# A change to a kernel

A Trainium2 kernel in raw Bass. Each change is traced through the code before it is run; then its result is given, and at the end why.

## The inputs

From the reference program:

~~~python
kernel_name = 'mk_adaln_ffn_d4_seqx_r8_746b77'
~~~

The reference program's inputs, by name, type and shape:

~~~text
x: float32 [64, 32, 512]
itok_B_8_3872: int32 [64]
itok_B_1_14: int32 [64]
itok_B_0_7: int32 [64]
itok_B_9_3973: int32 [64]
L0_cond_log_dt: float32 [32]
L0_cond_C: float32 [32, 64, 2]
L0_cond_log_A_real: float32 [32, 64]
L0_cond_A_imag: float32 [32, 64]
L0_cond_D: float32 [32]
L0_ffn_weight_fp8: float8_e4m3fn [512, 512]
L0_ffn_weight_scale: float32 [1]
L1_cond_weight: float32 [16, 512, 512]
L1_ffn_w1: float32 [1376, 512]
L1_ffn_w2: float32 [1376, 512]
L1_ffn_w3: float32 [512, 1376]
L2_cond_W: float32 [512, 512]
L2_cond_Wr: float32 [8, 512]
L2_cond_A: float32 [8, 16, 512]
L2_cond_B: float32 [8, 512, 16]
L2_ffn_Wq: float32 [64, 512]
L2_ffn_Wr: float32 [48, 64]
L2_ffn_aux_keys: float32 [128, 64]
L2_ffn_aux_values: float32 [128, 512]
L2_ffn_Wvd: float32 [32, 512]
L2_ffn_Wvu: float32 [512, 32]
L2_ffn_Wu1: float32 [128, 512]
L2_ffn_bu1: float32 [128]
L2_ffn_Wu2: float32 [1, 128]
L2_ffn_bu2: float32 [1]
L2_ffn_gate_w1: float32 []
L2_ffn_gate_bias: float32 []
L2_ffn_log_rel: float32 [128]
L3_cond_conv_w: float32 [1, 1, 5]
L3_ffn_W: float32 [512, 512]
L3_ffn_b: float32 [512]
L3_ffn_A: float32 [512, 32]
L3_ffn_Bmat: float32 [32, 512]
L3_ffn_LiMEs: float32 [8, 32]
~~~

## The kernel

This version passes the check below. Parts that the changes do not touch are left out, as marked.

~~~python
import numpy as np
import concourse.bass as bass
from concourse import mybir
from contextlib import ExitStack
f32 = mybir.dt.float32
f16 = mybir.dt.float16
bf16 = mybir.dt.bfloat16
i32 = mybir.dt.int32
u8 = mybir.dt.uint8
u16 = mybir.dt.uint16
ALU = mybir.AluOpType
ACT = mybir.ActivationFunctionType
AX = mybir.AxisListType
P = 128
NB, S, D = 64, 32, 512
TOK = NB * S
DC = D // P
TB = 4
TW = TOK // TB
# ... lines 20 to 25 left out
GH = 2
HG = S // GH
ADAPT = 16
GB = 4
GX = 3
GA = 3
NGR = (NB + ADAPT * (GB - 1)) // GB
# ... lines 33 to 39 left out
HALF = 1408
SENT = 6
CMULT = LC + LA
# ... lines 43 to 50 left out
ROUND = float(1.5 * 2 ** 23)
# ... lines 52 to 59 left out
C_MUL = C_ID + P
C_IOTA = C_MUL + CMULT
# ... lines 62 to 64 left out
C_COLS = C_BND + len(BOUNDS)
# ... lines 66 to 76 left out
def build(nc, A, out):
    ctx = ExitStack()
    with ctx:
        def sb(name, shape, dt=f32):
            return ctx.enter_context(nc.sbuf_tensor(name, shape, dt))
        ps = ctx.enter_context(nc.psum_tensor("ps", [P, 8, 512], f32))
        kpad = nc.dram_tensor("kpad", [S, KROW], f32, kind="Internal")
        xkeep = nc.dram_tensor("xkeep", [P, DC, TOK], f32, kind="Internal")
        X = sb("X", [P, DC, TOK])
        Yp = sb("Yp", [P, DC * TOK + GB * S])
        Up = sb("Up", [P, DC, TOK + (GB - 1) * S])
        yf = Yp[:, 0:DC * TOK]
        Y = yf.rearrange("p (c n) -> p c n", c=DC)
# ... lines 90 to 99 left out
        w3f = W3T[:, :, :].rearrange("p a b -> p (a b)")
# ... lines 101 to 104 left out
        cst = sb("cst", [P, C_COLS])
# ... lines 106 to 121 left out
        HQ = S // 4
        ksb = w2f[:, n0:n0 + HQ * LC].rearrange("p (h m) -> p h m", h=HQ)
        kdk = w2f[:, n0 + HQ * LC:n0 + 2 * HQ * LC].rearrange("p (h m) -> p h m", h=HQ)
        n0 += 2 * HQ * LC
        sm = w2f[:, n0:n0 + 32 * S].rearrange("p (k h) -> p k h", h=S)
        zpad = w3f[0:S, 5120:5120 + PAD]
        strips = [T[:, i, :, :] for i in range(2)] + [
# ... lines 129 to 135 stand in the diff
        leni = sb("leni", [P, 2, NB], i32)
        lenf = sb("lenf", [P, 2, NB])
        mnat = sb("mnat", [P, DC, NB])
        idc_i = sb("idc_i", [NB, 1], i32)
        idr_i = sb("idr_i", [NB, NB], i32)
        idc = sb("idc", [NB, 1])
        keyc = sb("keyc", [NB, 1])
# ... lines 143 to 145 left out
        oneh = sb("oneh", [NB, NB + ADAPT + 1])
        cnt = sb("cnt", [1, 4, ADAPT])
        gmat = sb("gmat", [1, NGR, ADAPT])
        gord = sb("gord", [1, ADAPT + 1 + NGR])
        order = sb("order", [1, NB + ADAPT + 1 + NGR], i32)
        NWS, WSINC = 4, [16, 16, 32, 16]
# ... lines 152 to 280 left out
        ysm = w3f[hi64, 3072:3072 + 4 * 40].rearrange("p (a b) -> p a b", a=4)
        l3w = w3f[:, 3584:5632].rearrange("p (c o) -> p c o", c=DC)
        yd = yf[hi64, 0:TOK]
        G = yf[:, TOK:2 * TOK]
        tmp = [yf[:, 2 * TOK + i * TW:2 * TOK + (i + 1) * TW] for i in range(2)]
        zq = yf[:, 0:TOK]
        results = [region[:, i * TW:(i + 1) * TW] for region, k in
                   ((w1f, 4), (tf, 4), (rawf, 4), (yf[:, 3 * TOK + 2 * TW:], 2), (vf, 2)) for i in range(k)]
        zg = yf[0:2 * E, 3 * TOK:3 * TOK + TOK // 2]
        var = sb("var", [P, TT, 2])
        lv = sb("lv", [P, TT])
        lvs = sb("lvs", [P, 2])
        lrn = sb("lrn", [P, TT])
# ... lines 294 to 300 stand in the diff
                p_prep a_v1 p_v2 p_lg d_gl a_ge d_gate p_ha a_ha p_gx d_hg p_c2 a_c2 g_xc
                p_tr d_st p_q a_q p_gup a_gu p_lr a_lr p_sc d_am a_pr a_lv p_lv a_sg d_un a_gt
                d_pn p_pt a_pt p_aux d_x3 p_za a_zt d_yd d_ys a_yg d_gex p_gb a_g d_zg p_sl d_mx g_mx d_lg3 a_e3 d_th a_mk
                d_w3 p_wt a_wt p_pm d_zp p_o d_o""".split():
            s[n] = ctx.enter_context(nc.semaphore(n))
        block = ctx.enter_context(nc.Block())
        UNITS = [(1, c) for c in range(NH)] + [(3, q) for q in range(4)]
# ... lines 308 to 322 stand in the diff
        K_UP = [AD_LAST - (-(W12 - AD_LAST) * (n + 1) // UP_A) if n < UP_A else
                min(W12 - (-(PARTS - W12) * (n + 1 - UP_A) // UP_B), PARTS) for n in range(TB * NH)]
        assert K_UP[-1] == PARTS and K_AD[-1] == AD_LAST
        W3_FIRST = NH
        def normed(eng, u):
            if u == 0:
                eng.wait_ge(s["g_nrm"], 1)
# ... lines 330 to 335 stand in the diff
            return range(K[i - 1] if i else first, K[i])
        def units_between(a, b):
            return [u for u in range(NU) if a < LEV * (u + 1) <= b]
        def turns_ffn0(n):
            return units_between(K_FFN0[n - 3] if n >= 3 else 0, K_FFN0[n - 2]) if n >= 2 else []
        def turns_ad(a):
            return units_between(K_AD[a - 3] if a >= 3 else K_FFN0[-1], K_AD[a - 2]) if a >= 2 else []
        def turns_up(n):
            late = units_between(K_AD[-2], PARTS)
            at = {u: next(i for i in range(TB * NH) if K_UP[i] >= LEV * (u + 1)) + (1 if u >= NU - 2 else 2) for u in late}
            return [u for u in late if min(at[u], TB * NH - 1) == n]
        def unit_shape(u):
            return (HCH[UNITS[u][1]], 2 * D) if UNITS[u][0] == 1 else (P, HALF)
# ... lines 349 to 352 left out
        def quant_dests(u):
            kind, c = UNITS[u]
# ... lines 355 to 383 left out
        def tok(tb):
            return slice(tb * TW, (tb + 1) * TW)
# ... lines 386 to 388 left out
        def _(sp):
            halves = [slice(half * MODES, (half + 1) * MODES) for half in range(2)]
            sp.dma_start(sm[:, 0, :], A["log_dt"].partition_broadcast(P)).then_inc(s["l_s4"], 16)
            for r in halves:
                sp.dma_start(sm[r, 1, :], A["log_A_real"]).then_inc(s["l_s4"], 16)
                sp.dma_start(sm[r, 2, :], A["A_imag"]).then_inc(s["l_s4"], 16)
            sp.dma_start(cst[:, :], A["const"]).then_inc(s["l_cst"], 16)
            for r in halves:
                sp.dma_start(sm[r, 3, :], A["C_re"]).then_inc(s["l_s5"], 16)
                sp.dma_start(sm[r, 4, :], A["C_im"]).then_inc(s["l_s5"], 16)
            sp.dma_start(leni[:, 0, :], A["len0"].partition_broadcast(P)).then_inc(s["l_len"], 16)
            sp.dma_start(leni[:, 1, :], A["len3"].partition_broadcast(P)).then_inc(s["l_len"], 16)
            sp.dma_start(w0u, A["w0"].bitcast(u8).rearrange("(c p) o -> p c o", p=P)).then_inc(s["l_w0"], 16)
            sp.dma_start(wsc[:, :], A["w0scale"].partition_broadcast(P)).then_inc(s["l_w0"], 16)
            sp.wait_ge(s["g_dsk"], 1)
            for q in range(4):
                sp.dma_start(sm[q * 32:q * 32 + 1, 5, 0:HQ], A["Dskip"][q * HQ:(q + 1) * HQ].rearrange("(a h) -> a h", a=1)
                             ).then_inc(s["l_dsk"], 16)
            for c in range(DC):
                sp.dma_start(uc[:, c, :], A["xconv"][c]).then_inc(s["l_u"], 16)
            def load_unit(u):
                kind, c = UNITS[u]
                if u >= 2:
                    sp.wait_ge(s["m_ready"], 15 * (u - 1))
                    sp.wait_ge(s[f"l_raw{u % 2}"], 32 * (u // 2))
                slot = raw[:, u % 2, :]
                got = s[f"l_raw{u % 2}"]
                if kind == 1:
                    h = HCH[c]
                    sp.dma_start(slot[0:h, 0:D], A["w1"][c * P:c * P + h, :]).then_inc(got, 16)
                    sp.dma_start(slot[0:h, D:2 * D], A["w2"][c * P:c * P + h, :]).then_inc(got, 16)
                else:
                    g, q = c // 2, c % 2
                    o = q * (2 * HID - HALF)
                    for k in range(2):
                        cols = slice(k * HALF // 2, (k + 1) * HALF // 2)
                        sp.dma_start(slot[:, cols], A["w3"][g * P:(g + 1) * P, o + cols.start:o + cols.stop]
                                     ).then_inc(got, 16)
            load_unit(0)
            sp.dma_start(X[:, :, :], A["xT"].rearrange("(c p) n -> p c n", p=P)).then_inc(s["l_x"], 16)
            kv = kpad.ap()
            sp.wait_ge(s["d_zp0"], 1)
            sp.dma_start(kv[:, 0:PAD], zpad).then_inc(s["l_kpz"], 16)
# ... lines 432 to 435 left out
            sp.wait_ge(s["l_kpz"], 16)
            for g in range(HG):
                if g >= NS:
                    sp.wait_ge(s["p_conv"], g - NS + 1)
                    sp.wait_ge(s[f"l_strip{g % NS}"], 16 * (g // NS))
                if g * GH % HQ == 0:
# ... lines 442 to 454 stand in the diff
                if w == 2:
                    sp.dma_start(w3f[:, 2 * DC * D:2 * DC * D + (DC - 1) * D].rearrange("p (c o) -> p c o", c=DC - 1),
                                 A["wa"][a][0:(DC - 1) * P, :].rearrange("(c p) o -> p c o", p=P)).then_inc(s["l_wa2"], 16)
                    sp.dma_start(wb, A["wa"][a][(DC - 1) * P:, :]).then_inc(s["l_wa2"], 16)
                else:
                    dst = wd if w == 0 else w3f[:, DC * D:2 * DC * D] if w == 1 else w3f[:, 0:DC * D]
                    sp.dma_start(dst.rearrange("p (c o) -> p c o", c=DC),
                                 A["wa"][a].rearrange("(c p) o -> p c o", p=P)).then_inc(s[f"l_wa{w}"], 16)
            sp.wait_ge(s["p_conv"], HG)
            sp.wait_ge(s["d_w0"], 1)
            for a in range(NWS - 1):
                load_adapter(a)
# ... lines 467 to 473 stand in the diff
                        load_unit(u + 2)
                    sp.wait_ge(s["d_ord"], 1)
                    sp.wait_ge(s["p_ffn0"], TB * DC)
                else:
                    done = sp.value_load(order[0:1, NB + a - NWS + 1:NB + a - NWS + 2], min_val=0, max_val=NGR)
# ... lines 479 to 486 stand in the diff
            for u in units_between(K_AD[-1 - NWS], PARTS):
                if u + 2 < NU:
                    load_unit(u + 2)
            sp.wait_ge(s["m_ready"], 15 * NU)
            for dst, name in ((l2a, "l2a"), (l2u, "wu1"), (l2q, "wq"), (wvd, "wvd")):
                sp.dma_start(dst, A[name].rearrange("(c p) o -> p c o", p=P)).then_inc(s["l_late"], 16)
            sp.dma_start(l2b, A["l2b"]).then_inc(s["l_late"], 16)
            sp.wait_ge(s["p_qt"], QB[NU])
            sp.wait_ge(s["p_gu"], TB * NH)
            sp.dma_start(l2w, A["l2w"].rearrange("(c p) o -> p c o", p=P)).then_inc(s["l_late"], 16)
            sp.dma_start(avT, A["avT"].rearrange("(c p) o -> p c o", p=P)).then_inc(s["l_prep"], 16)
            sp.dma_start(wvu, A["wvu"]).then_inc(s["l_prep"], 16)
            sp.dma_start(aT, A["l3aT"]).then_inc(s["l_prep"], 16)
            sp.wait_ge(s["p_down"], done_step(1, "1", OH - 1))
            sp.wait_ge(s["d_mix"], MIX["T1", 1])
            sp.wait_ge(s["l_keep"], 16 * TB)
            for tb in range(TB):
                sp.dma_start(X[:, :, tok(tb)], xkeep.ap()[:, :, tok(tb)]).then_inc(s["l_back"], 16)
            sp.wait_ge(s["p_down"], done_step(1, "5", OH - 1))
            sp.dma_start(wz[:, :, ZA:YM], A["l3a"].rearrange("(c p) o -> p c o", p=P)).then_inc(s["l_l3"], 16)
# ... lines 507 to 510 left out
            sp.dma_start(l3w, A["l3w"].rearrange("(c p) o -> p c o", p=P)).then_inc(s["l_l3w"], 16)
            sp.wait_ge(s["a_zt"], TB)
            sp.wait_ge(s["d_ys"], 1)
            for oc in range(DC):
                sp.dma_start(zq[oc * RANK:(oc + 1) * RANK, :], zt[ZA:YM, :]).then_inc(s["l_zq"], 16)
            for n in range(TB * DC):
                tb, oc = n // DC, n % DC
                sp.wait_ge(s["d_o"], n + 1)
                sp.dma_start(out[oc * P:(oc + 1) * P, tok(tb)], results[n]).then_inc(s["l_out"], 16)
            sp.wait_ge(s["l_out"], 16 * TB * DC)
        @block.gpsimd
        def _(pool):
            nc.gpsimd.memset(sm[:, 5, :], 0.0).then_inc(s["g_dsk"], 1)
            nc.gpsimd.memset(kdk, 0.0).then_inc(s["g_dsk"], 1)
            pool.dma_start(idc_i[:, :], A["ids"].rearrange("(n a) -> n a", a=1)).then_inc(s["l_ids"], 16)
            pool.dma_start(idr_i[:, :], A["ids"].partition_broadcast(NB)).then_inc(s["l_ids"], 16)
# ... lines 527 to 540 left out
                src = A["lang"][q]
                pool.dma_start(lan_i[q * S:(q + 1) * S, :], src.partition_broadcast(S)).then_inc(s["l_sml"], 16)
            pool.wait_ge(s["l_dsk"], 64)
            pool.wait_ge(s["g_dsk"], 2)
            nc.gpsimd.tensor_copy(kdk[:, :, 0], sm[:, 5, 0:HQ]).then_inc(s["g_dsk"], 1)
            h, w = unit_shape(0)
            pool.wait_ge(s["d_rmx"], 1)
# ... lines 548 to 553 stand in the diff
            pool.wait_ge(s["d_x1"], TB * DC)
            pool.sem_inc(s["g_xs"], g0 - GB + 1)
            for i, b in enumerate(first):
                pool.tensor_copy(Y[:, :, (g0 + i) * S:(g0 + i + 1) * S], X[:, :, bass.ds(b * S, S)]).then_inc(s["g_xs"], 1)
            with pool.Fori((g0 + 14) // 4, NB // 4) as t:
                bs = [pool.value_load(order[0:1, bass.ds(t * 4 + i, 1)], min_val=0, max_val=NB - 1) for i in range(4)]
                for i, b in enumerate(bs):
                    pool.tensor_copy(Y[:, :, bass.ds(t * (4 * S) + i * S, S)], X[:, :, bass.ds(b * S, S)]).then_inc(s["g_xs"], 1)
            nc.gpsimd.memset(Yp[:, DC * TOK:], 0.0).then_inc(s["g_xs"], GB)
            pool.wait_ge(s["l_back"], 16 * TB)
            for tb in range(TB - 2):
                pool.wait_ge(s["d_mix"], MIX["C21" if tb == 0 else "C12", 0, OH - 1])
                with pool.Fori(0, TW // S // 4) as t:
                    bs = [pool.value_load(order[0:1, bass.ds(t * 4 + (tb * (TW // S) + i), 1)], min_val=0, max_val=NB - 1)
                          for i in range(4)]
                    for i, b in enumerate(bs):
                        pool.tensor_tensor(X[:, :, bass.ds(b * S, S)], X[:, :, bass.ds(b * S, S)],
                                           fo[tb][:, :, bass.ds(t * (4 * S) + i * S, S)], ALU.add
                                           ).then_inc(s["g_x2"], 1)
            pool.wait_ge(s["p_down"], done_step(1, "5", OH - 1))
            nc.gpsimd.memset(wz[:, :, 2 * E:ZA], 0.0).then_inc(s["g_pad"], 1)
# ... lines 575 to 583 left out
        def _(act):
# ... lines 585 to 592 left out
            def level(m):
                u, i = divmod(m, LEV)
                h, w = unit_shape(u)
                normed(act, u)
                if m >= 2:
                    act.wait_ge(s["m_used"], m - 1)
                nc.scalar.activation(above[0:h, m % 2, 0:w], raw[0:h, u % 2, 0:w], ACT.Relu,
                                     scale=STEEP, bias=cst[0:h, C_BND + i:C_BND + i + 1]).then_inc(s["m_ready"], 1)
            def evac_quant(u):
                for m, pairs in enumerate(quant_dests(u)):
                    act.wait_ge(s["p_qt"], QB[u] + m + 1)
# ... lines 604 to 626 stand in the diff
                lo, hi = bounds[a:a + 2]
                with act.If(lo < hi), act.Fori(lo, hi) as g:
                    t = act.value_load(order[0:1, bass.ds(g + (NB + ADAPT + 1), 1)], min_val=0, max_val=NB - 1)
                    act.wait_ge(s["p_ad"], g + 2)
                    act.wait_ge(s["ad_out"], g + NG)
                    act.activation(Up[:, :, bass.ds(t * S, GB * S)],
                                   gslot[:, bass.ds(g % NG, 1), :, :].rearrange("p a c n -> p (a c) n"),
                                   ACT.Copy).then_inc(s["ad_out"], 1)
                for u in turns_ad(a):
                    evac_quant(u)
            def layer1_out(p):
                for o in range(OH):
                    act.wait_ge(s["p_down"], done_step(p, "1", o))
                    if p:
                        act.wait_ge(s["d_mix"], MIX["U3", p - 1, o])
                    nc.scalar.activation(u1[o], ps[:, BANK1["1"] + o, :], ACT.Copy).then_inc(s["a_out1"], 1)
                for o in range(OH):
                    act.wait_ge(s["p_c10"], OH * p + o + 1)
                    if p:
                        act.wait_ge(s["d_mix"], MIX["T4", p])
                    nc.scalar.activation(fo[2 * p + 1][:, OH + o, :], ps[:, BANK1["c"] + o, :], ACT.Copy).then_inc(s["a_out1"], 1)
# ... lines 648 to 666 left out
            act.wait_ge(s["m_used"], 15 * NU)
            nc.scalar.activation(v1, ps[0:VB, 5, 0:NSLOT], ACT.Copy).then_inc(s["a_v1"], 1)
            nc.scalar.activation(rk, ps[0:RDIM, 4, 0:NSLOT], ACT.Copy, scale=float(RDIM ** -0.5)).then_inc(s["a_rk"], 1)
            nc.scalar.activation(wrn, ps[0:RDIM, 4, NSLOT:NSLOT + BOT], ACT.Copy).then_inc(s["a_rk"], 1)
            act.wait_ge(s["p_w16"], 1)
            nc.scalar.activation(wz[:, :, E:2 * E], ps[:, 6, 0:DC * E].rearrange("p (c e) -> p c e", c=DC),
                                 ACT.Copy).then_inc(s["a_w16"], 1)
            act.wait_ge(s["p_v2"], 1)
            nc.scalar.activation(v2, ps[:, 7, :], ACT.Copy).then_inc(s["a_v2"], 1)
            nc.scalar.activation(v2T, ps[:, 5, :].rearrange("p (c k) -> p c k", c=DC), ACT.Copy).then_inc(s["a_v2"], 1)
            act.wait_ge(s["p_rke"], 1)
            nc.scalar.activation(kk[0:BOT, 0:NSLOT], ps[0:BOT, 4, 256:256 + NSLOT], ACT.Copy).then_inc(s["a_kk"], 1)
            act.wait_ge(s["d_x2"], NB)
            act.wait_ge(s["g_x2"], NB // 2)
            def logits(tb):
                act.wait_ge(s["p_lgt"], tb + 1)
                if tb:
                    act.wait_ge(s["p_lg"], tb)
                nc.scalar.activation(lgT, ps[:, 1, 0:P], ACT.Copy).then_inc(s["a_lgt"], 1)
# ... lines 686 to 725 left out
            def turned(tb):
                act.wait_ge(s["p_pt"], tb + 1)
                nc.scalar.activation(PT[:, tok(tb)], ps[:, 4 + tb % 2, :], ACT.Copy).then_inc(s["a_pt"], 1)
            def slices(tb):
                act.wait_ge(s["p_za"], tb + 1)
                nc.scalar.activation(zt[:, tok(tb)], ps[0:YM, tb, :], ACT.Copy).then_inc(s["a_zt"], 1)
# ... lines 732 to 739 left out
            for tb in range(TB):
                act.wait_ge(s["p_gb"], tb + 1)
                nc.scalar.activation(G[:, tok(tb)], ps[:, tb % 2, :], ACT.Copy).then_inc(s["a_g"], 1)
# ... lines 743 to 746 left out
            for k in range(2):
                act.wait_ge(s["p_wt"], k + 1)
                nc.scalar.activation(wT[:, k * 512:(k + 1) * 512], ps[0:E, k, :], ACT.Copy).then_inc(s["a_wt"], 1)
        @block.tensor
        def _(pe):
            def mm(o, l, r, start, stop, **kw):
                return nc.tensor.matmul(o, l, r, start=start, stop=stop, **kw)
            pe.wait_ge(s["d_pp"], 1)
            pe.wait_ge(s["d_kz"], 1)
# ... lines 756 to 760 left out
            pe.wait_ge(s["l_cst"], 16)
# ... lines 762 to 764 left out
            mm(ps[0:1, 5, NB:NB + ADAPT + 1], ones[0:NB, 0:1], oneh[:, NB:], True, True).then_inc(s["p_ord"], 1)
            def turn_unit(u):
                kind, c = UNITS[u]
                pe.wait_ge(s["d_dq"], u + 1)
                n = QB[u]
                acc = acc_of(u)
                groups = []
                if kind == 1:
                    h = HCH[c]
                    for m in range(2):
                        groups.append([(ps[:, QBANK[n + m], k * P:k * P + h],
                                        acc[0:h, m * D + k * P:m * D + (k + 1) * P], h) for k in range(DC)])
                else:
                    o = (c % 2) * (HALF - HID)
                    for m, c0 in enumerate(range(0, NH, 4)):
                        groups.append([(ps[0:HCH[i], QBANK[n + m], (i - c0) * P:(i - c0 + 1) * P],
                                        acc[:, o + i * P:o + i * P + HCH[i]], P) for i in range(c0, min(c0 + 4, NH))])
                for m, group in enumerate(groups):
                    if free_bank(n + m):
                        pe.wait_ge(s["a_qt"], free_bank(n + m))
                    elif n + m < 2:
                        pe.wait_ge(s["d_k"], 1)
                    else:
                        pe.wait_ge(s["d_x1"], TB * DC)
                    for dst, src, h in group:
# ... lines 790 to 826 stand in the diff
                lo, hi = bounds[a:a + 2]
                pe.wait_ge(s[f"l_wa{a % NWS}"], WSINC[a % NWS] * (a // NWS + 1))
                with pe.If(lo < hi), pe.Fori(lo, hi) as g:
                    t = pe.value_load(order[0:1, bass.ds(g + (NB + ADAPT + 1), 1)], min_val=0, max_val=NB - 1)
                    pe.wait_ge(s["d_xs"], GX)
                    pe.wait_ge(s["a_xs"], GA)
                    pe.wait_ge(s["ad_out"], g + 1)
                    pe.wait_ge(s["g_xs"], t + 1)
                    for oc in range(DC):
                        for c in range(DC):
                            last = mm(gslot[:, bass.ds(g % NG, 1), oc, :].rearrange("p a n -> p (a n)"),
                                      WS[a % NWS][c][:, oc * P:(oc + 1) * P],
                                      Yp[:, bass.ds(t * S + c * TOK, GB * S)], c == 0, c == DC - 1)
# ... lines 840 to 865 left out
            def step(p, kind, o):
# ... lines 867 to 869 left out
                if kind == "1":
                    if p:
                        pe.wait_ge(s["d_mix"], MIX["U2", p - 1, o])
                    pe.wait_ge(s["d_h"], 1 + max(UPS.index((lo, c)) for c in range(NH)))
                    terms = [(A11[:, k, oc], H[lo, k]) for k in range(KH)]
                elif kind == "2":
                    if p:
                        pe.wait_ge(s["a_out1"], out_done("C10", p - 1, o))
                    terms = [(A12[:, k, oc], H[lo, KH + k]) for k in range(KH)]
                    rest = (oc, lo)
                elif kind == "6":
                    if p:
                        pe.wait_ge(s["d_mix"], MIX["C21", p - 1, o])
                    pe.wait_ge(s["d_mix"], MIX["T2", p])
                    terms = [(S2[:, k, oc], T2[k]) for k in range(KH)]
                elif kind == "3":
                    pe.wait_ge(s["d_mix"], MIX["C12", p - 1, o] if p else MIX["S4"])
                    pe.wait_ge(s["d_h"], 1 + max(UPS.index((hi, c)) for c in range(NH)))
# ... lines 888 to 906 left out
                if rest:
                    cols, tb = rest
# ... lines 909 to 1139 left out
        def _(dve):
            V = nc.vector
            count = [0]
            def link(ins):
                count[0] += 1
                ins.then_inc(s["v_step"], 1)
                dve.wait_ge(s["v_step"], count[0])
            def tt(o, a, b, op):
                link(V.tensor_tensor(o, a, b, op))
            def ts(o, a, x, y, op0, op1):
                link(V.tensor_scalar(o, a, x, y, op0, op1))
            def stt(o, a, x, b, op0, op1):
                link(V.scalar_tensor_tensor(out=o, in0=a, scalar=x, in1=b, op0=op0, op1=op1))
# ... lines 1153 to 1179 left out
            f_, n_ = sl_[8], sl_[13]
# ... lines 1181 to 1235 left out
            dve.wait_ge(s["g_dsk"], 3)
            V.tensor_tensor(ksb, ps[:, 6, 0:HQ * LC].rearrange("p (h c) -> p h c", c=LC), kdk, ALU.add).then_inc(s["d_k"], 1)
            dve.wait_ge(s["l_ids"], 32)
# ... lines 1239 to 1249 left out
            def start_unit(u):
                h, w = unit_shape(u)
                nb = w // BLK
                dve.wait_ge(s[f"l_raw{u % 2}"], 32 * (u // 2 + 1))
                r = raw[0:h, u % 2, 0:w].rearrange("p (n k) -> p n k", k=BLK)
                am_ = amax[0:h, u % 2, 0:nb]
                if u == 1:
                    normed(dve, 0)
                link(V.tensor_reduce(am_, r, AX.X, ALU.max, apply_absolute_value=True))
                link(V.tensor_scalar(rmax[0:h, 0:nb], am_, 0.0, None, ALU.is_equal))
                tt(rmax[0:h, 0:nb], rmax[0:h, 0:nb], am_, ALU.add)
                V.reciprocal(rmax[0:h, 0:nb], rmax[0:h, 0:nb]).then_inc(s["d_rmx"], 1)
                dve.wait_ge(s["d_rmx"], u + 1)
                if u == 0:
                    return
                V.tensor_tensor(r, r, rmax[0:h, 0:nb].unsqueeze(2).to_broadcast([h, nb, BLK]), ALU.mult
                                ).then_inc(s["d_nrm"], 1)
                normed(dve, u)
            def level(m):
                u, i = divmod(m, LEV)
                h, w = unit_shape(u)
                ac = acc_of(u)[0:h, 0:w]
                if m == LEV:
                    for q in range(4):
                        dve.wait_ge(s[f"l_kp{q}"], 16)
                if i == 0 and banks_before(u):
                    dve.wait_ge(s["p_qt"], banks_before(u))
                if i == 5 and u + 1 < NU:
                    start_unit(u + 1)
                dve.wait_ge(s["m_ready"], m + 1)
                src = above[0:h, m % 2, 0:w]
                if i == 0:
                    V.tensor_scalar(ac, src, float(STEPS[0]), float(NF4[0]), ALU.min, ALU.add
                                    ).then_inc(s["m_used"], 1)
                else:
                    V.scalar_tensor_tensor(out=ac, in0=src, scalar=float(STEPS[i]), in1=ac,
                                           op0=ALU.min, op1=ALU.add).then_inc(s["m_used"], 1)
                dve.wait_ge(s["m_used"], m + 1)
                if i == LEV - 1:
                    nb = w // BLK
                    acb = ac.rearrange("p (n k) -> p n k", k=BLK)
                    V.tensor_tensor(acb, acb, amax[0:h, u % 2, 0:nb].unsqueeze(2).to_broadcast([h, nb, BLK]), ALU.mult
                                    ).then_inc(s["d_dq"], 1)
# ... lines 1293 to 1350 stand in the diff
            dve.wait_ge(s["d_conv"], HG)
            for c in range(DC):
                link(V.tensor_scalar(mnat[:, c, :], lenf[:, 1, :], cst[:, C_L + c:C_L + c + 1], None, ALU.is_gt))
            for a in range(ADAPT):
                for k in parts_of(K_AD, a, K_FFN0[-1]):
                    level(k)
            def hidden(n):
# ... lines 1358 to 1361 left out
                if n == X_FIRST:
                    dve.wait_ge(s["l_keep"], 16 * TB)
                    dve.wait_ge(s["a_xs"], GA)
                    dve.wait_ge(s["g_xs"], NB - GB + 1)
# ... lines 1366 to 1396 left out
            def mix(o, a, b, op):
                V.tensor_tensor(o, a, b, op).then_inc(s["d_mix"], 1)
            def sums1(p):
# ... lines 1400 to 1404 left out
                dve.wait_ge(s["d_mix"], MIX["T1", p])
# ... lines 1406 to 1410 left out
            def sums4(p):
                dve.wait_ge(s["p_down"], done_step(p, "2", OH - 1))
                dve.wait_ge(s["d_mix"], MIX["T2", p])
# ... lines 1414 to 1483 left out
            V.tensor_scalar(akT[0:BOT, :], akT[0:BOT, :], float(BOT ** -0.5), None, ALU.mult).then_inc(s["d_ak"], 1)
# ... lines 1485 to 1505 left out
            V.tensor_copy(wz[:, :, YM:], mnat[:, :, :]).then_inc(s["d_wz"], 1)
            dve.wait_ge(s["l_l3w"], 16)
            V.tensor_copy(wz[:, :, 0:E], l3w[:, :, 0:E]).then_inc(s["d_wz"], 1)
# ... lines 1509 to 1670 left out
~~~

## The check

Each version is built for the chip and then run in the instruction-level simulator with its race detector on. The run must end, and the outputs must be finite and agree with the reference within bounds. A version can fail by a data race, a semaphore race, a deadlock, NaN or inf, wrong values, a read of memory that it has not written, or a refusal by the build. The simulator fills memory that was never written with NaN and refuses most reads of bytes that still belong to an earlier tile.

## Change 1, to the kernel above

~~~diff
--- before.py
+++ after.py
@@ -129,7 +129,10 @@
             w3f[:, 2048 + i * GH * D:2048 + (i + 1) * GH * D].rearrange("p (k l) -> p k l", k=GH) for i in range(3)]
         NS = len(strips)
         w0u = w1f[:, 4992:5504].bitcast(u8).rearrange("p (c o) -> p c o", c=DC)
-        w0 = w3f[:, 0:2048].rearrange("p (c o) -> p c o", c=DC)
+        w0 = w3f[:, 0:DC * D // 2].bitcast(bf16).rearrange("p (c o) -> p c o", c=DC)
+        stage = [yf[:, 6144 + i * TW:6144 + (i + 1) * TW] for i in range(4)]
+        pieces = [[yf[:, (q * 3 + j) * 1024:(q * 3 + j + 1) * 1024].bitcast(bf16).rearrange("p (c n) -> p c n", c=DC)
+                   for j in range(3)] for q in range(2)]
         h16a = acc[:, 0:1024].bitcast(u16).rearrange("p (c o) -> p c o", c=DC)
         h16b = raw[:, 1, 0:1024].bitcast(u16).rearrange("p (c o) -> p c o", c=DC)
         wsc = sb("wsc", [P, 1])
@@ -294,7 +297,7 @@
         den = sb("den", [P, TT])
         gq = sb("gq", [P, 6, TT])
         s = {}
-        for n in """l_zq g_xs a_xs d_nrm m_ready m_used g_nrm d_xs p_w16 a_rk a_v2 p_rke a_kk g_pad d_wz p_va a_va p_lgt a_lgt l_l3 a_w16 d_w16 d_ak d_rmx g_x2 l_cst l_s4 l_s5 l_w0 l_u l_x l_len l_ids l_kpz l_kp0 l_kp1 l_kp2 l_kp3 l_dsk g_dsk d_kz l_keep l_back l_strip0 l_strip1 l_strip2 l_strip3 l_strip4 l_raw0 l_raw1 l_wa0 l_wa1 l_wa2 l_wa3 l_late l_prep l_l3w p_c10 d_mix a_out1
+        for n in """l_zq g_xs a_xs d_nrm m_ready m_used g_nrm d_xs p_w16 a_rk a_v2 p_rke a_kk g_pad d_wz p_va a_va p_lgt a_lgt l_l3 a_w16 d_w16 d_ak d_rmx g_x2 l_cst l_s4 l_s5 l_w0 l_u l_x l_len l_ids l_kpz l_kp0 l_kp1 l_kp2 l_kp3 l_dsk g_dsk d_kz l_keep l_back l_strip0 l_strip1 l_strip2 l_strip3 l_strip4 l_raw0 l_raw1 l_wa0 l_wa1 l_wa2 l_wa3 l_late l_prep l_l3w p_c10 d_mix a_p1 a_p2 d_res g_p3 a_out1
                 l_sml l_diag l_bm l_out d_sl
                 v_step d_ones d_zp0 d_ang a_ang d_pp p_k d_k d_w0 p_conv d_conv p_ffn0 d_x1
                 d_oneh p_ord d_ord p_ad ad_out  d_dq p_qt a_qt p_gu a_silu d_h p_down d_x2
@@ -308,15 +311,26 @@
         NU = len(UNITS)
         LEV = len(BOUNDS)
         PARTS = LEV * NU
-        NCV, NF0, NAD = 10, 26, 50
-        UP_A, UP_B = 21, 21
-        BANKS0 = [4, 5, 0, 1, 2, 3]
+        NCV, NF0, NAD = 8, 16, 50
+        UP_A, UP_B = 24, 18
+        GB0 = HG // TB
+        SLOTS0 = [("c", g) for g in range(2 * GB0)]
+        for t in range(TB):
+            SLOTS0 += [("f", t * DC + oc) for oc in range(DC)] + [("c", g) for g in range((t + 2) * GB0, min((t + 3) * GB0, HG))]
+        SLOTS0 = [x for x in SLOTS0 if x[0] == "f" or x[1] < HG]
+        BANKS0 = [4, 5] * 4 + [4, 5, 0, 1, 2, 3, 4, 5]
         BANKS_ST = [3, 2, 5, 3]
         BANKS_AUX = [6, 7, 4, 5]
         BANKS3 = [2, 3, 6, 7, 4, 5, 0, 1]
         QB = np.cumsum([0] + [2 if k == 1 else (NH + 3) // 4 for k, _ in UNITS]).tolist()
-        K_CONV = [min(max(g - 4, 0), NCV) for g in range(HG)]
-        K_FFN0 = [NCV + min(2 * (n + 1), NF0) for n in range(TB * DC)]
+        K0, have = {}, 0
+        for kind, i in SLOTS0:
+            have += (i >= HG - NCV) if kind == "c" else (i + 1) * NF0 // (TB * DC) - i * NF0 // (TB * DC)
+            K0[kind, i] = have
+        K_FFN0 = [K0["f", n] for n in range(TB * DC)]
+        def parts0(slot):
+            i = SLOTS0.index(slot)
+            return range(K0[SLOTS0[i - 1]] if i else 0, K0[slot])
         AD_LAST = K_FFN0[-1] + NAD
         K_AD = [K_FFN0[-1] + (a + 1) * NAD // ADAPT for a in range(ADAPT)]
         W12 = LEV * NH
@@ -330,6 +344,10 @@
             else:
                 eng.wait_ge(s["d_nrm"], u)
         QBANK = [6 + i % 2 if i < QB[2] else 4 + i % 4 for i in range(QB[NU])]
+        def piece_at(g):
+            return g // GB0 % 2, slice(g % GB0 * GH * NB, (g % GB0 + 1) * GH * NB)
+        def staged(g):
+            return stage[g % 4].rearrange("p (c n) -> p c n", c=DC)
         def free_bank(i):
             return max([j + 1 for j in range(i) if QBANK[j] == QBANK[i]], default=0)
         def parts_of(K, i, first=0):
@@ -442,13 +460,11 @@
                     sp.wait_ge(s[f"l_kp{g * GH // HQ}"], 16)
                 sp.dma_start(strips[g % NS], bass.AP(kpad, g * GH * KROW + 1, [[1, P], [KROW, GH], [1, D]])
                              ).then_inc(s[f"l_strip{g % NS}"], 16)
-                if g == NS - 1:
+                if g == HG - 4:
                     sp.wait_ge(s["d_w0"], 1)
                     load_unit(1)
-                for u in units_between(K_CONV[g - NS - 1] if g > NS else 0, K_CONV[g - NS]) if g >= NS else []:
-                    load_unit(u + 2)
             def keep(tb):
-                sp.wait_ge(s["d_x1"], (tb + 1) * DC)
+                sp.wait_ge(s["d_x1"], TB * DC)
                 sp.dma_start(xkeep.ap()[:, :, tok(tb)], X[:, :, tok(tb)]).then_inc(s["l_keep"], 16)
             def load_adapter(a):
                 w = a % NWS
@@ -467,7 +483,6 @@
             for tb in range(TB - 1):
                 for u in units_between(K_FFN0[tb * DC - 1] if tb else 0, K_FFN0[tb * DC + DC - 1]):
                     load_unit(u + 2)
-                keep(tb)
             for a in range(NWS - 1, ADAPT):
                 if a == NWS - 1:
                     for u in units_between(K_FFN0[(TB - 1) * DC - 1], K_FFN0[-1]):
@@ -479,8 +494,8 @@
                     sp.wait_ge(s["p_ad"], done + 1)
                     sp.wait_ge(s[f"l_wa{a % NWS}"], WSINC[a % NWS] * (a // NWS))
                 load_adapter(a)
-                if a == NWS:
-                    keep(TB - 1)
+                if NWS <= a < NWS + TB:
+                    keep(a - NWS)
                 if a >= NWS:
                     for u in units_between(K_AD[a - NWS - 1] if a > NWS else K_FFN0[-1], K_AD[a - NWS]):
                         load_unit(u + 2)
@@ -548,6 +563,11 @@
             r = raw[0:h, 0, 0:w].rearrange("p (n k) -> p n k", k=BLK)
             nc.gpsimd.tensor_tensor(r, r, rmax[0:h, 0:w // BLK].unsqueeze(2).to_broadcast([h, w // BLK, BLK]),
                                     ALU.mult).then_inc(s["g_nrm"], 1)
+            for g in range(HG):
+                pool.wait_ge(s["a_p2"], g + 1)
+                q, cols = piece_at(g)
+                nc.gpsimd.tensor_tensor(pieces[q][2][:, :, cols], staged(g), pieces[q][1][:, :, cols], ALU.subtract
+                                        ).then_inc(s["g_p3"], 1)
             pool.wait_ge(s["d_ord"], 1)
             g0 = GX + GA
             first = [pool.value_load(order[0:1, g0 + i:g0 + i + 1], min_val=0, max_val=NB - 1) for i in range(14)]
@@ -604,23 +624,39 @@
                     for dst, src in pairs:
                         last = nc.scalar.activation(dst, src, ACT.Copy)
                     last.then_inc(s["a_qt"], 1)
+            def first_piece(g):
+                q, cols = piece_at(g)
+                act.wait_ge(s["d_conv"], g + 1)
+                if g >= 2 * GB0:
+                    act.wait_ge(s["p_ffn0"], DC * (g // GB0 - 1))
+                nc.scalar.activation(pieces[q][0][:, :, cols], staged(g), ACT.Copy).then_inc(s["a_p1"], 1)
+            def second_piece(g):
+                q, cols = piece_at(g)
+                act.wait_ge(s["d_res"], g + 1)
+                nc.scalar.activation(pieces[q][1][:, :, cols], staged(g), ACT.Copy).then_inc(s["a_p2"], 1)
             bounds = []
-            for k in range(K_FFN0[-1]):
-                level(k)
-                if k == LEV + 9:
-                    evac_quant(0)
-                if k == NCV:
-                    act.wait_ge(s["d_ord"], 1)
-                if k >= NCV and len(bounds) <= ADAPT:
-                    a = len(bounds)
-                    bounds.append(act.value_load(order[0:1, NB + a:NB + a + 1], min_val=0, max_val=NGR))
+            for kind, i in SLOTS0:
+                for k in parts0((kind, i)):
+                    level(k)
+                if kind == "c":
+                    first_piece(i)
+                    if i:
+                        second_piece(i - 1)
+                else:
+                    if i == 0:
+                        act.wait_ge(s["d_ord"], 1)
+                    if i == 2 * DC:
+                        second_piece(HG - 1)
+                    if i == 3 * DC:
+                        evac_quant(0)
+                    for a in range(len(bounds), min(len(bounds) + 2, ADAPT + 1)):
+                        bounds.append(act.value_load(order[0:1, NB + a:NB + a + 1], min_val=0, max_val=NGR))
             act.sem_inc(s["ad_out"], NG)
             first = [act.value_load(order[0:1, GX + i:GX + i + 1], min_val=0, max_val=NB - 1) for i in range(GA)]
             act.wait_ge(s["d_x1"], TB * DC)
             for i, b in enumerate(first):
                 act.activation(Y[:, :, (GX + i) * S:(GX + i + 1) * S], X[:, :, bass.ds(b * S, S)], ACT.Copy
                                ).then_inc(s["a_xs"], 1)
-            evac_quant(1)
             for a in range(ADAPT):
                 for k in parts_of(K_AD, a, K_FFN0[-1]):
                     level(k)
@@ -790,37 +826,48 @@
                         last = nc.tensor.transpose(dst, src, ident[0:h, 0:h])
                     last.then_inc(s["p_qt"], 1)
             pe.wait_ge(s["l_u"], 16 * DC)
-            for g in range(HG):
+            def conv(g):
                 pe.wait_ge(s[f"l_strip{g % NS}"], 16 * (g // NS + 1))
-                if g >= 6:
-                    pe.wait_ge(s["d_conv"], g - 5)
-                if g == 5:
-                    pe.wait_ge(s["d_ord"], 1)
-                bank = ps[:, g % 6, :].rearrange("p (c k b) -> p c k b", c=DC, k=GH)
+                if g >= 4:
+                    pe.wait_ge(s["d_conv"], g - 3)
+                bank = ps[:, g % 4, :].rearrange("p (c k b) -> p c k b", c=DC, k=GH)
                 for k in range(GH):
                     h = g * GH + k
                     for lag in range(DC):
                         last = mm(bank[:, lag:, k, :], strips[g % NS][:, k, lag * P:(lag + 1) * P],
                                   uc[:, 0:DC - lag, h * NB:(h + 1) * NB], lag == 0, lag == DC - 1)
                 last.then_inc(s["p_conv"], 1)
-            pe.wait_ge(s["d_conv"], HG)
-            pe.wait_ge(s["d_w0"], 1)
-            pe.wait_ge(s["d_ord"], 1)
             bounds = []
-            for n in range(TB * DC):
-                tb, oc = n // DC, n % DC
-                if n >= len(BANKS0):
-                    pe.wait_ge(s["d_x1"], n - len(BANKS0) + 1)
+            def ffn0(n):
+                t, oc = n // DC, n % DC
+                if n == 0:
+                    pe.wait_ge(s["d_w0"], 1)
+                    pe.wait_ge(s["d_ord"], 1)
+                if oc == 0:
+                    pe.wait_ge(s["a_p1"], (t + 1) * GB0)
+                    pe.wait_ge(s["a_p2"], (t + 1) * GB0)
+                    pe.wait_ge(s["g_p3"], (t + 1) * GB0)
+                before = [m for m in range(n) if BANKS0[m] == BANKS0[n]]
+                if before:
+                    pe.wait_ge(s["d_x1"], before[-1] + 1)
+                elif n >= 2 * DC:
+                    pe.wait_ge(s["d_conv"], HG)
                 for c in range(DC):
-                    last = mm(ps[:, BANKS0[n % len(BANKS0)], :], w0[:, c, oc * P:(oc + 1) * P], Y[:, c, tok(tb)], c == 0, c == DC - 1)
+                    for j in range(3):
+                        last = mm(ps[:, BANKS0[n], :], w0[:, c, oc * P:(oc + 1) * P], pieces[t % 2][j][:, c, :],
+                                  c == 0 and j == 0, c == DC - 1 and j == 2)
                 last.then_inc(s["p_ffn0"], 1)
-                for u in turns_ffn0(n):
-                    if u == 0:
-                        turn_unit(u)
-                if n < TB * DC - 1:
-                    bounds += [pe.value_load(order[0:1, NB + a:NB + a + 1], min_val=0, max_val=NGR)
-                               for a in range(len(bounds), min(len(bounds) + 2, ADAPT + 1))]
-            turn_unit(1)
+            for kind, i in SLOTS0:
+                if kind == "c":
+                    conv(i)
+                else:
+                    ffn0(i)
+                    for u in turns_ffn0(i):
+                        if u == 0:
+                            turn_unit(u)
+                    if i < TB * DC - 1:
+                        for a in range(len(bounds), min(len(bounds) + 2, ADAPT + 1)):
+                            bounds.append(pe.value_load(order[0:1, NB + a:NB + a + 1], min_val=0, max_val=NGR))
             pe.wait_ge(s["ad_out"], NG)
             pe.sem_inc(s["p_ad"], 1)
             for a in range(ADAPT):
@@ -1293,58 +1340,75 @@
                     dve.wait_ge(s["d_dq"], u + 1)
             def conv_out(g):
                 dve.wait_ge(s["p_conv"], g + 1)
-                V.tensor_tensor(Y.rearrange("p c (b s) -> p c s b", s=S)[:, :, g * GH:(g + 1) * GH, :],
-                                ps[:, g % 6, :].rearrange("p (c k b) -> p c k b", c=DC, k=GH),
+                if g >= 4:
+                    dve.wait_ge(s["g_p3"], g - 3)
+                V.tensor_tensor(stage[g % 4].rearrange("p (c k b) -> p c k b", c=DC, k=GH),
+                                ps[:, g % 4, :].rearrange("p (c k b) -> p c k b", c=DC, k=GH),
                                 mnat[:, :, :].unsqueeze(2).to_broadcast([P, DC, GH, NB]), ALU.mult
                                 ).then_inc(s["d_conv"], 1)
-            start_unit(0)
-            dve.wait_ge(s["l_w0"], 32)
-            link(V.tensor_copy(h16a, w0u))
-            link(V.tensor_scalar(h16b, h16a, 0x7F, 7, ALU.bitwise_and, ALU.logical_shift_left))
-            link(V.tensor_scalar(h16a, h16a, 0x80, 8, ALU.bitwise_and, ALU.logical_shift_left))
-            link(V.tensor_tensor(h16a, h16a, h16b, ALU.bitwise_or))
-            V.tensor_scalar(w0, h16a.bitcast(f16), 256.0, None, ALU.mult).then_inc(s["d_w0"], 1)
-            dve.wait_ge(s["p_ord"], 1)
-            link(V.tensor_copy(order[:, 0:NB], ps[0:1, 5, 0:NB]))
-            n_, m_, w_, e_ = (cnt[:, i, :] for i in range(4))
-            link(V.tensor_copy(gord[:, 0:ADAPT + 1], ps[0:1, 5, NB:NB + ADAPT + 1]))
-            tt(n_, gord[:, 1:ADAPT + 1], gord[:, 0:ADAPT], ALU.subtract)
-            ts(m_, n_, 1.0 / GB, 0.5 - 0.5 / GB, ALU.mult, ALU.add)
-            ts(m_, m_, ROUND, None, ALU.add, ALU.bypass)
-            ts(m_, m_, ROUND, None, ALU.subtract, ALU.bypass)
-            link(V.memset(gord[:, 0:1], 0.0))
-            link(V.tensor_copy(gord[:, 1:ADAPT + 1], m_))
-            step = 1
-            while step < ADAPT:
-                link(V.tensor_copy(w_, gord[:, 1:ADAPT + 1]))
-                tt(gord[:, 1 + step:ADAPT + 1], w_[:, step:], w_[:, 0:ADAPT - step], ALU.add)
-                step *= 2
-            giota = cst[0:1, C_IOTA:C_IOTA + NGR]
-            tt(gmat[:, :, :], giota.unsqueeze(2).to_broadcast([1, NGR, ADAPT]),
-               gord[:, 1:ADAPT + 1].unsqueeze(1).to_broadcast([1, NGR, ADAPT]), ALU.is_ge)
-            stt(e_, m_, -float(GB), n_, ALU.mult, ALU.add)
-            tt(gmat[:, :, :], gmat[:, :, :], cnt[:, 3:4, :].to_broadcast([1, NGR, ADAPT]), ALU.mult)
-            link(V.tensor_reduce(gord[:, ADAPT + 1:], gmat[:, :, :], AX.X, ALU.add))
-            stt(gord[:, ADAPT + 1:], giota, float(GB), gord[:, ADAPT + 1:], ALU.mult, ALU.add)
-            V.tensor_copy(order[:, NB:], gord[:, :]).then_inc(s["d_ord"], 1)
+            def rest_of(g):
+                q, cols = piece_at(g)
+                dve.wait_ge(s["a_p1"], g + 1)
+                V.tensor_tensor(staged(g), staged(g), pieces[q][0][:, :, cols], ALU.subtract).then_inc(s["d_res"], 1)
+            def dequantise_w0():
+                dve.wait_ge(s["l_w0"], 32)
+                link(V.tensor_copy(h16a, w0u))
+                link(V.tensor_scalar(h16b, h16a, 0x7F, 7, ALU.bitwise_and, ALU.logical_shift_left))
+                link(V.tensor_scalar(h16a, h16a, 0x80, 8, ALU.bitwise_and, ALU.logical_shift_left))
+                link(V.tensor_tensor(h16a, h16a, h16b, ALU.bitwise_or))
+                V.tensor_scalar(w0, h16a.bitcast(f16), 256.0, None, ALU.mult).then_inc(s["d_w0"], 1)
+            def order_sequences():
+                dve.wait_ge(s["p_ord"], 1)
+                link(V.tensor_copy(order[:, 0:NB], ps[0:1, 5, 0:NB]))
+                n_, m_, w_, e_ = (cnt[:, i, :] for i in range(4))
+                link(V.tensor_copy(gord[:, 0:ADAPT + 1], ps[0:1, 5, NB:NB + ADAPT + 1]))
+                tt(n_, gord[:, 1:ADAPT + 1], gord[:, 0:ADAPT], ALU.subtract)
+                ts(m_, n_, 1.0 / GB, 0.5 - 0.5 / GB, ALU.mult, ALU.add)
+                ts(m_, m_, ROUND, None, ALU.add, ALU.bypass)
+                ts(m_, m_, ROUND, None, ALU.subtract, ALU.bypass)
+                link(V.memset(gord[:, 0:1], 0.0))
+                link(V.tensor_copy(gord[:, 1:ADAPT + 1], m_))
+                step = 1
+                while step < ADAPT:
+                    link(V.tensor_copy(w_, gord[:, 1:ADAPT + 1]))
+                    tt(gord[:, 1 + step:ADAPT + 1], w_[:, step:], w_[:, 0:ADAPT - step], ALU.add)
+                    step *= 2
+                giota = cst[0:1, C_IOTA:C_IOTA + NGR]
+                tt(gmat[:, :, :], giota.unsqueeze(2).to_broadcast([1, NGR, ADAPT]),
+                   gord[:, 1:ADAPT + 1].unsqueeze(1).to_broadcast([1, NGR, ADAPT]), ALU.is_ge)
+                stt(e_, m_, -float(GB), n_, ALU.mult, ALU.add)
+                tt(gmat[:, :, :], gmat[:, :, :], cnt[:, 3:4, :].to_broadcast([1, NGR, ADAPT]), ALU.mult)
+                link(V.tensor_reduce(gord[:, ADAPT + 1:], gmat[:, :, :], AX.X, ALU.add))
+                stt(gord[:, ADAPT + 1:], giota, float(GB), gord[:, ADAPT + 1:], ALU.mult, ALU.add)
+                V.tensor_copy(order[:, NB:], gord[:, :]).then_inc(s["d_ord"], 1)
             dve.wait_ge(s["l_len"], 32)
             link(V.tensor_copy(lenf[:, :, :], leni[:, :, :]))
             for c in range(DC):
                 link(V.tensor_scalar(mnat[:, c, :], lenf[:, 0, :], cst[:, C_L + c:C_L + c + 1], None, ALU.is_gt))
-            for g in range(HG):
-                for k in parts_of(K_CONV, g):
+            start_unit(0)
+            for kind, i in SLOTS0:
+                for k in parts0((kind, i)):
                     level(k)
-                conv_out(g)
-            dve.wait_ge(s["l_x"], 16)
-            for n in range(TB * DC):
-                tb, oc = n // DC, n % DC
-                if n == (TB - 1) * DC:
-                    first = [dve.value_load(order[0:1, i:i + 1], min_val=0, max_val=NB - 1) for i in range(GX)]
-                for k in parts_of(K_FFN0, n, K_CONV[-1]):
-                    level(k)
-                dve.wait_ge(s["p_ffn0"], n + 1)
-                V.scalar_tensor_tensor(out=X[:, oc, tok(tb)], in0=ps[:, BANKS0[n % len(BANKS0)], :], scalar=wsc[:, 0:1],
-                                       in1=X[:, oc, tok(tb)], op0=ALU.mult, op1=ALU.add).then_inc(s["d_x1"], 1)
+                if kind == "c":
+                    conv_out(i)
+                    if i:
+                        rest_of(i - 1)
+                    if i == 1:
+                        dequantise_w0()
+                    if i == 3:
+                        order_sequences()
+                    continue
+                if i == 0:
+                    dve.wait_ge(s["l_x"], 16)
+                if i == 2 * DC:
+                    rest_of(HG - 1)
+                if i == (TB - 1) * DC:
+                    first = [dve.value_load(order[0:1, j:j + 1], min_val=0, max_val=NB - 1) for j in range(GX)]
+                t, oc = i // DC, i % DC
+                dve.wait_ge(s["p_ffn0"], i + 1)
+                xs = X[:, oc, :].rearrange("p (b s) -> p s b", s=S)[:, t * GB0 * GH:(t + 1) * GB0 * GH, :]
+                V.scalar_tensor_tensor(out=xs, in0=ps[:, BANKS0[i], :].rearrange("p (s b) -> p s b", b=NB), scalar=wsc[:, 0:1],
+                                       in1=xs, op0=ALU.mult, op1=ALU.add).then_inc(s["d_x1"], 1)
             dve.wait_ge(s["d_x1"], TB * DC)
             for i, b in enumerate(first):
                 dve.tensor_copy(Y[:, :, i * S:(i + 1) * S], X[:, :, bass.ds(b * S, S)]).then_inc(s["d_xs"], 1)
~~~

### Trace

1. Hunks in order.
- `w0` becomes bf16 in w3f[0:1024]. `stage` (4 x 512 columns) and `pieces` (2 x 3 x 1024 columns, as bf16) are laid in `yf`.
- New semaphores: a_p1, a_p2, d_res, g_p3.
- NCV, NF0, UP_A, UP_B, BANKS0, SLOTS0 and K0 change; K_CONV goes.
- Helpers `piece_at` and `staged` are added.
- SP: unit 1 loads at g == 12, and `keep` moves to adapters 4..7.
- Pool makes piece 3, and ACT makes pieces 1 and 2. ACT's evac_quant(0) moves and evac_quant(1) goes.
- PE: conv and ffn0 interleave, conv banks are g % 4, and each ffn0 group has 12 matmuls.
- DVE: conv_out goes to stage, `rest_of` is new, w0 dequantisation and ordering move, and the X view changes.

2. Schedule by hand. HG = 16 and GB0 = 4, so the slots are c0-7, f0-3, c8-11, f4-7, c12-15, f8-11, f12-15. Each f slot and each of c8..c15 has one level. K_FFN0 = 1..4, 9..12, 17..20, 21..24. LEV is 15 (`15 * NU`). Level 14 falls in c14, level 15 in c15, level 20 in f12.

3. Space. Pieces end at 6 x 1024 = 6144. Stage runs 6144 + 4 x 512 = 8192 = DC * TOK. A piece has 2048 bf16 = 4 x 512, and `cols` is 128 wide. w0 has 2048 bf16 = 4 x 512. Strips in w3f begin at 2048. These fit without overlap.

4. Does the stage ring race? conv_out(g) writes stage[g % 4] after g_p3 >= g-3, that is, Pool finished g-4. Pool waited a_p2, ACT waited d_res, and DVE's `rest_of` waited a_p1. So all readers of the old contents are covered by that chain.

5. Can that chain deadlock? At c4, conv_out(4) needs g_p3 >= 1. This needs second_piece(0) in ACT slot c1, which needs rest_of(0) in DVE slot c1, which needs first_piece(0) in ACT slot c0. At c15, conv_out needs g_p3 >= 12; second_piece(11) is in ACT slot c12 and rest_of(11) in DVE slot c12. Each prerequisite is in an earlier slot.

6. Are pieces overwritten while PE reads them? first_piece(8) waits p_ffn0 >= 4 and first_piece(12) waits 8. The PE does f0-3 before c8 and f4-7 before c12, so both are reachable. Pieces 2 and 3 of those groups come after through d_res and a_p2, ordered behind the same wait.

7. Does ffn0 see its pieces? ffn0(4) needs 8 of each; second_piece(7) sits in ACT slot c8, whose first_piece(8) needs d_conv 9 and p_ffn0 4. PE runs c8..c11 before f4, so it proceeds. ffn0(12) needs 16; rest_of(15) runs on DVE at i == 8 before the wait for p_ffn0 9, and second_piece(15) on ACT at i == 8. ffn0(8) itself needs only 12. No cycle.

8. PSUM. conv(g) reuses bank g % 4 after d_conv >= g-3, so g-4 was read. ffn0 uses 4,5 through n = 9, then 0,1,2,3,4,5. ffn0(2) waits d_x1 >= 1. ffn0(10) to (13) have no `before`, and wait d_conv >= 16. ffn0(14) waits d_x1 >= 9. ffn0(0) waits d_ord, which follows DVE's read of bank 5. No bank is shared by two engines at once.

9. Values. The dequantised w0 comes from 8-bit codes with three mantissa bits, so bf16 holds it exactly. Pieces are round(x), round(x - p1), and the remainder, about 24 bits in all. Both matmul operands are bf16 and PSUM accumulates fp32; start is only c == 0 and j == 0, stop only at the last. Piece columns are (s, b), eight s by 64 b; `xs` is X viewed (b s) to (s b) at t*8..t*8+8. The orders match. Pool reads and writes SBUF only.

10. Unit 0. h16b is in raw[:, 1], and load_unit(1) waits d_w0, signalled after conv_out(1). SP reaches g == 12 after p_conv >= 8. DVE needs l_raw1 at level 5 in c9, so no block. h16a in `acc` is read before level 0, in DVE order. PE turns unit 0 where 15 lies in (12, 17]: n = 10. d_dq 1 comes in c14. Its banks 6,7 need d_k only. ACT evacuates at f12, after f10's turn becomes possible.

11. Does level 15 in c15 hang or race? It waits l_kp0..3, already required by strip loads. It also waits p_qt if banks_before(1) is nonzero; unit 0 turns only after ffn0(10), which needs d_conv 16, and conv_out(15) follows level 15 on DVE. That would be a deadlock with a single accumulator. `acc_of` and `banks_before` are left out. The l_kp waits at m == LEV point to a second accumulator in w2f, which gives unit 1 no such wait. `uc`, at 8192 fp32 columns feeding fp32 strips, seems too wide for w2f. This stays the main unseen risk.

12. Unit 1 ends at 30 = K_AD[1]. turns_ad(3) covers (27, 30], and ACT's printed loop evacuates it there, replacing the removed call. Its banks 6,7 wait a_qt. SP load_unit(3) falls at a = 5 and is needed at level 35 in adapter 3; it waits for adapters 0 and 1 and m_ready 30. Both are reachable.

13. Tail. AD_LAST = 74. Unit 3 (60) turns at a = 13; unit 4 (75) exceeds K_AD[14] = 70, so turns_up takes it; nothing lies in (67, 70]. K_UP ends at 165 + 60 = 225 = PARTS, so the assert holds. Unit 10 finishes at n = 23 and turns at 25. The order of UPS is left out, but old numbers put that turn at 22, so a small shift.

14. `keep` waits d_x1 16 and reads X before l_keep permits later writes; it is issued at a = 4..7. Adapter 3 overwrites w0 only after p_ffn0 16. Y is refilled by DVE, ACT and Pool after d_x1 16, past every piece read. Bounds reach 17 by f8 on both engines.

15. Weighing. Nothing printed fails. The riskiest new access is the reuse of pieces under the PE, closed by `act.wait_ge(s["p_ffn0"], DC * (g // GB0 - 1))`. What remains is the unseen accumulator wait at level 15 and the unseen order of up steps. The forecast is a pass.

Verdict before the run: it passes the check (chance of passing: 79 in 100).

### Result

The version passed the check. It also gave the right result on a Trainium2 chip.

## Why change 1 passed

A near version deadlocked:

~~~text
DeadlockException: Deadlock detected!
simulate(): machine quiescent with 8 timeline(s) still parked — deadlock:
  Core 0: PE waits for DVE, DVE waits for ACT, ACT waits for PE.
  The program has branches, so an instruction said to be still to come may never run.
  Core 0: PE is stuck at I-3781 (EventSemaphore, just before kernel.py:827): d_dq (Sem187) is 1 and must be >= 2. DVE I-7417 (TensorTensor, kernel.py:1340) would add 1, but comes 11 instructions after I-7400, where DVE is stuck; 13 more instructions would add to it.
[cut]
~~~

From that version to this one:

~~~diff
--- before.py
+++ after.py
@@ -658,5 +658,4 @@
                 act.activation(Y[:, :, (GX + i) * S:(GX + i + 1) * S], X[:, :, bass.ds(b * S, S)], ACT.Copy
                                ).then_inc(s["a_xs"], 1)
-            evac_quant(1)
             for a in range(ADAPT):
                 for k in parts_of(K_AD, a, K_FFN0[-1]):
@@ -870,5 +869,4 @@
                         for a in range(len(bounds), min(len(bounds) + 2, ADAPT + 1)):
                             bounds.append(pe.value_load(order[0:1, NB + a:NB + a + 1], min_val=0, max_val=NGR))
-            turn_unit(1)
             pe.wait_ge(s["ad_out"], NG)
             pe.sem_inc(s["p_ad"], 1)
~~~

The easiest place to break was the turn of unit 1. `LEV` is 15, so its last level is number 29. Before the change `K_FFN0[-1]` was 10 + 26 = 36, and unit 1 was complete before the adapters. Now `K_FFN0[-1]` is 24, so levels 24 to 29 run inside the adapter loop, up to `K_AD[1]` = 30.

The near version kept `turn_unit(1)` and `evac_quant(1)` ahead of that loop. ACT then waited in `act.wait_ge(s["p_qt"], QB[u] + m + 1)` for PE, before issuing `level(24)`. PE waited at `pe.wait_ge(s["d_dq"], u + 1)`; the message gives `d_dq` as 1 with 2 needed. The missing increment is DVE's TensorTensor at the end of unit 1, 11 instructions beyond its stop, likely at `dve.wait_ge(s["m_ready"], m + 1)` for level 24. That closes PE, DVE, ACT.

The passing version drops both calls. `turns_ad(3)` covers (27, 30] and holds unit 1, and ACT's loop reaches it after issuing levels up to `K_AD[3]` = 36. The rule comes from the code's waits and the message: an in-order stream must issue what its awaited partner needs before it waits.

The trace in hindsight. The forecast was right. Step 12 decided it: unit 1 ends at 30 = `K_AD[1]`, and `turns_ad(3)` takes it. It named only the ACT call as removed and did not work out the cycle of keeping the calls.

Steps 11 and 13 rested on left-out lines: `banks_before`, `acc_of` and `UPS`. Step 11's guess that `uc` is too wide for w2f stays unproved. The result settles that no `p_qt` wait blocks level 15 in c15 and that the shifted up steps do not hang. The chip run was right too.

To carry over. When a change lowers how many levels of a shared pipeline run before a phase, recompute which units are complete there, and check that fixed turn and evacuation calls do not precede the levels they depend on.
